# A change to a kernel

A Trainium2 kernel in raw Bass. Each change is traced through the code before it is run; then its result is given, and at the end why.

## The inputs

From the reference program:

~~~python
kernel_name = 'mk_vit_tower_postln_d1_tok_img2048_r4_b4a069'
~~~

The reference program's inputs, by name, type and shape:

~~~text
x: float32 [8, 256, 64, 2]
L0_tok_log_dt: float32 [256]
L0_tok_log_w_real: float32 [256, 64]
L0_tok_w_imag: float32 [256, 64]
L0_attn_w_qkv: float32 [1536, 512]
L0_attn_wo: float32 [512, 512]
L0_attn_lambda_q1: float32 [32]
L0_attn_lambda_q2: float32 [32]
L0_attn_lambda_k1: float32 [32]
L0_attn_lambda_k2: float32 [32]
L0_attn_gamma: float32 [512]
L0_attn_beta: float32 [512]
L0_ffn_gate_w: float32 [64, 512]
L0_ffn_gu_w: float32 [64, 256, 512]
L0_ffn_dp_w: float32 [64, 512, 128]
L0_ffn_sh_gate_w: float32 [128, 512]
L0_ffn_sh_up_w: float32 [128, 512]
L0_ffn_sh_down_w: float32 [512, 128]
L0_ffn_sh_gate1_w: float32 [1, 512]
~~~

## The kernel

This version passes the check below. Parts that the changes do not touch are left out, as marked.

~~~python
import concourse.bass as bass
from concourse import mybir
from contextlib import ExitStack
import math
import numpy as np
F32 = mybir.dt.float32
F32R = mybir.dt.float32r
BF16 = mybir.dt.bfloat16
I32 = mybir.dt.int32
U32 = mybir.dt.uint32
ACT = mybir.ActivationFunctionType
ALU = mybir.AluOpType
AX = mybir.AxisListType
P = 128
BATCH, SEQ, MODES, LEN = 8, 256, 64, 512
TOK = BATCH * SEQ
TILES = TOK // P
FCH = LEN // P
FINE = 64
COARSE = LEN // FINE
ROUND = 1.5 * 2.0 ** 23
TURN = 6.2831845
INV_TURN = 1.0 / (2.0 * math.pi)
CONST = {}
def const_table():
    parts = {}
# ... lines 27 to 35 left out
    for name, f in (("q", scaler), ("k", np.float32(1))):
        c = np.concatenate([cos, cos], 1) * f
        s = np.concatenate([-sin, sin], 1) * f
        for u in range(2):
# ... lines 40 to 46 stand in the diff
    parts["phase_v"] = (0.25 - 0.25 * half)[:, None]
    parts["phase_a"] = (0.25 + 0.25 * half)[:, None]
    parts["phase_b"] = (0.50 + 0.25 * half)[:, None]
    parts["minus_half"] = np.full((P, 1), -0.5)
# ... lines 51 to 57 left out
class Steps:
    def __init__(self, sem):
        self.sem, self.start, self.n = sem, 0, 0
# ... lines 61 to 64 left out
    def wait(self, engine, n=None):
        engine.wait_ge(self.sem, self.start + (self.n if n is None else n))
def bc(ap, axis, n):
    a = ap.unsqueeze(axis)
    shape = list(a.shape)
    shape[axis] = n
    return a.to_broadcast(shape)
def tok_phase(nc, w_qkv, wq, wq_loaded, c_in, log_dt, lwr, wim, consts_in, consts, hT):
    HB = 16
    NB = SEQ // HB
    with ExitStack() as ctx:
        sb = lambda n, s, d=F32: ctx.enter_context(nc.sbuf_tensor("a_" + n, s, d))
        sem = lambda n: ctx.enter_context(nc.semaphore("a_" + n))
# ... lines 78 to 80 left out
        dt, ew, dr, di, ti, e, th, rs, rc, s_, c_, qr, qi, tmp = [sm[:, i, :] for i in range(14)]
        tmpb, w2, wi2, er, ei = ldt[:], lw[:], tmp, th, dt
        U = sb("U", [P, 4, SEQ, COARSE])
        mag, ta, tb, work = [U[:, i] for i in range(4)]
        A, B = sb("A", [P, SEQ, COARSE]), sb("B", [P, SEQ, COARSE])
        EV = sb("EV", [P, SEQ, FINE])
        tT, t2, kk, V = [U[:, i].rearrange("p (t h x) a -> p t h (x a)", t=2, h=HB) for i in range(4)]
# ... lines 88 to 92 left out
        angle, phased, rounded, residue, sine = sem("angle"), sem("phased"), sem("rounded"), sem("residue"), sem("sine")
        v_ready, g2_ready, g_ready, products, evac = sem("v"), sem("g2"), sem("g"), sem("products"), sem("evac")
        exps_in, exps = sem("exps_in"), sem("exps")
        g1_free, b_steps = sem("g1"), sem("coarse_b")
        cst = lambda n: consts[:, CONST[n][0]:CONST[n][0] + CONST[n][1]]
        EB = 32
        with nc.Block() as block:
            @block.sync
            def _(sp):
                sp.dma_start(ldt[:], log_dt.partition_broadcast(P)).then_inc(loaded, 16)
                halves = (slice(0, P // 2), slice(P // 2, P))
                for half in halves:
                    sp.dma_start(lw[half, :], lwr).then_inc(loaded, 16)
                    sp.dma_start(wi[half, :], wim).then_inc(loaded, 16)
                sp.dma_start(consts[:], consts_in).then_inc(loaded, 16)
                for half in halves:
                    for r in range(2):
                        sp.dma_start(C[half, r], c_in[r]).then_inc(c_loaded, 16)
                loads_weights(sp, w_qkv, wq, 0).then_inc(wq_loaded, 16)
            @block.gpsimd
            def _(pool):
# ... lines 114 to 120 stand in the diff
                nc.gpsimd.tensor_tensor(bt, ta, bc(qi, 2, COARSE), ALU.mult).then_inc(b_steps, 1)
                pool.wait_ge(b_steps, 2)
                nc.gpsimd.tensor_tensor(B[:], B[:], bt, ALU.subtract).then_inc(b_steps, 1)
# ... lines 124 to 126 left out
                with nc.gpsimd.Fori(0, NB // 2) as i:
                    for par in range(2):
# ... lines 129 to 135 stand in the diff
            def _(dve):
                st = Steps(dve_s)
                V_ = nc.vector
                def do(ins, wait=True):
                    st.inc(ins)
                    if wait:
                        st.wait(dve)
# ... lines 143 to 192 left out
                dve.wait_ge(exps, SEQ // EB)
                with V_.Fori(0, NB // 2) as i:
                    for par in range(2):
                        n = i * 2 + par
                        hs = bass.ds(n * HB, HB)
                        dve.wait_ge(rounded, n + 1)
                        V_.scalar_tensor_tensor(kk[:, par], kk[:, par], ROUND, t2[:, par], ALU.subtract, ALU.subtract).then_inc(residue, 1)
                        dve.wait_ge(products, n)
                        V_.tensor_tensor(G[:, par], bc(C[:, 0, hs], 2, COARSE), bc(A[:, hs], 3, BATCH), ALU.mult).then_inc(g1_free, 1)
# ... lines 202 to 205 left out
                        V_.tensor_tensor(V[:, par], kk[:, par], EV[:, hs], ALU.mult).then_inc(v_ready, 1)
            @block.scalar
            def _(act):
# ... lines 209 to 213 left out
                A_.activation(e, dr, ACT.Exp, scale=-1.0).then_inc(act_s, 1)
# ... lines 215 to 252 left out
            def _(pe):
                pe.sem_inc(products, 1)
                pe.sem_inc(evac, 1)
                with nc.tensor.Fori(0, NB // 2) as i:
                    for par in range(2):
                        n = i * 2 + par
                        pe.wait_ge(g_ready, n + 2)
                        pe.wait_ge(v_ready, n + 2)
                        pe.wait_ge(evac, n)
                        for h in range(HB):
                            for odd in range(2):
                                ins = nc.tensor.matmul(ps[64 * odd:64 * odd + 64, par, h], V[:, par, h],
                                                       G[:, par, h].rearrange("p (j o) c -> p o j c", o=2)[:, odd],
                                                       start=True, stop=True)
                        ins.then_inc(products, 1)
# ... lines 268 to 270 left out
def attention_phase(nc, hT, y, wq, wq_loaded, w_qkv, lambdas, consts):
    UN = 2 * HEADS
    with ExitStack() as ctx:
        sb = lambda n, s, d=F32: ctx.enter_context(nc.sbuf_tensor("b_" + n, s, d))
        sem = lambda n: ctx.enter_context(nc.semaphore("b_" + n))
        pb = lambda n, s: ctx.enter_context(nc.psum_tensor("b_" + n, s, F32))
        cst = lambda n: consts[:, CONST[n][0]:CONST[n][0] + CONST[n][1]]
        W = [wq, sb("wk", [P, FCH, LEN]), sb("wv", [P, FCH, LEN])]
# ... lines 279 to 306 left out
        def walk(engine, slot):
            for j in range(LAG):
                slot(0, 0, j)
            with engine.Fori(0, BATCH // 2 - 1) as i:
                for j in range(LAG, HEAD_PAIRS):
                    slot(i * 2, 0, j)
                for j in range(HEAD_PAIRS):
                    slot(i * 2 + 1, 1, j)
                for j in range(LAG):
                    slot(i * 2 + 2, 0, j)
            for j in range(LAG, HEAD_PAIRS):
                slot(BATCH - 2, 0, j)
            for j in range(HEAD_PAIRS + LAG):
                slot(BATCH - 1, 1, j)
# ... lines 321 to 330 left out
        with nc.Block() as block:
            @block.sync
            def _(sp):
                for x in (1, 2):
                    load = loads_weights(sp, w_qkv, W[x], x)
                    load.then_inc(wkv_loaded[x - 1], 16)
                    if x == 1:
                        for i, l in enumerate(lambdas):
                            sp.dma_start(lam[:, i, :], l.partition_broadcast(P)).then_inc(lam_loaded, 16)
# ... lines 340 to 364 left out
                V_.tensor_copy(maskb[:, 0:P], cst("before")).then_inc(setup, 1)
# ... lines 366 to 498 left out
            def _(pe):
# ... lines 500 to 525 left out
                def scores(m, j, g, par):
# ... lines 527 to 534 left out
                    T_.matmul(out, identb[:], bc(mask, 1, 2), start=False, stop=True, skip_group_check=True).then_inc(s_scores, 1)
                def slot(c, par, j):
                    now, mixed, turned = behind(c, par, j, 0), behind(c, par, j, 2), behind(c, par, j, LAG)
                    begin, mid, end = pieces(PE_PIECES, c, j)
# ... lines 539 to 593 left out
PE_PIECES, DVE_PIECES, ACT_PIECES = {}, {}, {(0, START): [("take",)]}
# ... lines 595 to 608 left out
        put(PE_PIECES, PLAN["turns"][_n][_i], "turn", *divmod(_n, 2), _i)
EXPERTS, TOPK, INTER = 64, 8, 128
# ... lines 611 to 616 stand in the diff
        sem = lambda n: ctx.enter_context(nc.semaphore("c_" + n))
        pb = lambda n, s: ctx.enter_context(nc.psum_tensor("c_" + n, s, F32))
        cst = lambda n: consts[:, CONST[n][0]:CONST[n][0] + CONST[n][1]]
        Wo = sb("Wo", [P, FCH, LEN])
# ... lines 621 to 629 left out
        hs = sb("hs", [P, 2, FCH, P])
        z = sb("z", [P, LEN])
        zT = sb("zT", [P, FCH, P])
        h1 = sb("h1", [P, LEN])
        h1T = sb("h1T", [P, FCH, P])
        bn, mv, rstd = sb("bn", [P, 6]), sb("mv", [P, 2]), sb("rstd", [P, 2])
        top, topi, topf = sb("top", [P, TOPK]), sb("topi", [P, TOPK], U32), sb("topf", [P, TOPK])
        negtop, wsum = sb("negtop", [P, 1]), sb("wsum", [P, 2])
        onehot, picked = sb("onehot", [P, TOPK, EXPERTS]), sb("picked", [P, TOPK, EXPERTS])
# ... lines 639 to 655 stand in the diff
        rooted, h1_kept, h1_turned, h1_taken, joint = (sem(n) for n in ("root", "h1_kept", "h1_turned", "h1_taken", "joint"))
        s_ex, s_w8, counted, i_turned, i_taken, down, ended = (
            sem(n) for n in ("ex", "w8", "counted", "i_turned", "i_taken", "down", "ended"))
        h1_stored, listed = [sem("h1_stored0"), sem("h1_stored1")], [sem("listed0"), sem("listed1")]
        passed, passed_p, passed_s = sem("passed"), sem("passed_pool"), sem("passed_sync")
        LOADS = 16 * 3
        FIRST, LAST, RAMP = -1, TILES + 2, 5
        def walk(engine, step):
            turns = (TILES - 2 - (FIRST + RAMP)) // 2
            for c in range(FIRST, FIRST + RAMP):
                step(0, c)
            with engine.Fori(0, turns) as i:
                for c in (FIRST + RAMP, FIRST + RAMP + 1):
                    step(i * 2, c)
            for c in range(FIRST + RAMP + 2 * turns, LAST + 1):
                step(0, c)
        def tile(base, c, off):
            n = c + off
            if isinstance(base, int) and not 0 <= n < TILES:
                return None
            return base + n, n % 2, (not isinstance(base, int)) or n >= 2
        with nc.Block() as block:
            @block.sync
            def _(sp):
                sp.dma_start(Wo[:], d["wo"].rearrange("(j p) n -> p j n", p=P)).then_inc(loaded, 16)
                for i, n in enumerate(("gamma", "beta")):
                    for u in range(2):
# ... lines 683 to 694 stand in the diff
                    if late:
                        sp.wait_ge(h1_stored[par], (n - par) * 8)
                    sp.dma_start(h1_out[:, bass.ds(n, 1)], y[:, bass.ds(n, 1)]).then_inc(h1_stored[par], 16)
                store(0, 0, False)
                store(1, 1, False)
                with nc.sync.Fori(1, TILES // 2) as i:
                    for par in range(2):
# ... lines 702 to 714 stand in the diff
                        pool.wait_ge(s_ln, n * LN + 3)
                        nc.gpsimd.tensor_tensor(rstd[:, 1:2], rstd[:, 0:1], cst("minus_half"), ALU.pow).then_inc(rooted, 1)
                    if t := tile(base, c, -2):
                        n, par, _ = t
                        pool.wait_ge(s_rk, n * RK + RK)
                        pool.sem_inc(passed_p, 1)
# ... lines 721 to 727 stand in the diff
            @block.vector
            def _(dve):
                V_ = nc.vector
                st = Steps(setup)
                def do(s, ins, wait=True, alone=False):
                    s.inc(ins)
                    if wait:
                        s.wait(dve)
                    if alone:
                        dve.sem_inc(passed, 1)
                do(st, V_.tensor_copy(beforeb[:], cst("before")), False)
# ... lines 739 to 745 stand in the diff
                dve.sem_inc(passed, 1)
                for t in range(TILES):
                    do(st, V_.bn_aggr(tok_mv[:, t], bna[:, t]), False)
                assert st.n == TOKEN_STATS
                st.wait(dve)
# ... lines 751 to 766 left out
                def step(base, c):
                    if t := tile(base, c, -2):
# ... lines 769 to 772 left out
                        dve.sem_inc(passed, 1)
# ... lines 774 to 778 left out
                        do(q, V_.tensor_tensor(onehot[:], bc(cst("experts"), 1, TOPK), bc(topf[:], 2, EXPERTS), ALU.is_equal))
# ... lines 780 to 815 left out
                    if t := tile(base, c, -2):
# ... lines 817 to 819 left out
                        kept = lambda x: x[:, bass.ds(n * TOPK, TOPK)]
                        dve.wait_ge(counted, n + 1)
                        do(q, V_.tensor_tensor(R[:], pC[:, 0:EXPERTS], carry, ALU.add))
# ... lines 823 to 833 stand in the diff
                        assert q.n == RK
                        V_.tensor_scalar(kept(rw), kept(rw), wsum[:, 1:2], None, ALU.mult)
                    if t := tile(base, c, 0):
# ... lines 837 to 851 left out
            def _(act):
                A_ = nc.scalar
                def residual(n, par, late):
                    if late:
                        act.wait_ge(joined, n - 1)
                    A_.activation(hs[:, par], hT[:, :, bass.ds(n * P, P)], ACT.Copy).then_inc(hs_taken, 1)
                def step(base, c):
                    first = isinstance(base, int)
                    if t := tile(base, c, -1):
# ... lines 861 to 864 left out
                        A_.activation(h1[:], y[:, bass.ds(n, 1)].rearrange("p o n -> p (o n)"), ACT.Copy).then_inc(h1_kept, 1)
                    if t := tile(base, c, -2):
# ... lines 867 to 874 left out
                        A_.activation(rw[:, bass.ds(n * TOPK, TOPK)], top[:], ACT.Exp, bias=negtop[:], accum_out=wsum[:, 0:1]).then_inc(s_w8, 1)
# ... lines 876 to 882 left out
                    if t := tile(base, c, -1):
# ... lines 884 to 887 left out
                        A_.activation(h1T[:].rearrange("p j n -> p (j n)"), pX[:], ACT.Copy).then_inc(h1_taken, 1)
# ... lines 889 to 896 left out
            def _(pe):
# ... lines 898 to 900 left out
                T_.matmul(pC[:, 0:2 * TILES], cst("group"), tok_mv[:].rearrange("p t a -> p (t a)"), start=True, stop=True).then_inc(group, 1)
                pe.wait_ge(setup, SPREAD)
                T_.matmul(pC[:, 0:TILES], cst("group"), diff[:], start=True, stop=True).then_inc(group, 1)
                pe.wait_ge(loaded, LOADS)
                def step(base, c):
                    first = isinstance(base, int)
# ... lines 907 to 933 left out
                    if t := tile(base, c, -2):
# ... lines 935 to 939 left out
                        T_.matmul(pC[:, EXPERTS:2 * EXPERTS], onesb[:], chosen[:], start=True, stop=True).then_inc(counted, 1)
# ... lines 941 to 958 left out
                walk(T_, step)
TOKEN_STATS = 3 + 3 * TILES
# ... lines 961 to 972 stand in the diff
    with ExitStack() as ctx:
        sb = lambda n, s, dt=F32: ctx.enter_context(nc.sbuf_tensor("d_" + n, s, dt))
        sem = lambda n: ctx.enter_context(nc.semaphore("d_" + n))
# ... lines 976 to 990 stand in the diff
        X = sb("X", [P, RING, LEN])
        XT = sb("XT", [P, 2, LEN])
# ... lines 993 to 1000 stand in the diff
        st_s = sem("setup")
        listg, turned, ready = [sem("list_rows0"), sem("list_rows1")], sem("rows_turned"), sem("tables")
        wl = [sem(f"weights{u}") for u in range(RING)]
        xl = [sem(f"gathered{u}") for u in range(RING)]
# ... lines 1005 to 1020 stand in the diff
        with nc.Block() as block:
            @block.vector
            def _(dve):
                V_ = nc.vector
                st = Steps(st_s)
                def do(ins, wait=True):
                    st.inc(ins)
                    if wait:
                        st.wait(dve)
                do(V_.tensor_scalar(nt[:], keep["counts"], 1.0 / P, (P - 1.0) / (2 * P), ALU.mult, ALU.add))
# ... lines 1031 to 1034 left out
                while s < EXPERTS:
                    do(V_.tensor_copy(cum[:, 1 - a, 0:s], cum[:, a, 0:s]), False)
# ... lines 1037 to 1044 stand in the diff
                for g in range(2):
                    do(V_.tensor_scalar(behind[:, g], incl, tt[:, g:g + 1], None, ALU.is_le), False)
                st.wait(dve)
                do(V_.tensor_tensor(picked[:, 0], behind[:], bc(nt[:], 1, 2), ALU.mult), False)
                do(V_.tensor_tensor(picked[:, 1], behind[:], bc(used[:], 1, 2), ALU.mult), False)
# ... lines 1050 to 1062 stand in the diff
                do(V_.tensor_scalar(livef[:, 1:2], livef[:, 0:1], ROUND, ROUND, ALU.add, ALU.subtract))
                do(V_.tensor_copy(live[:], livef[:, 1:2]), False)
                dve.wait_ge(turned, 1)
                for i, bank in enumerate(table_banks):
                    do(V_.tensor_copy(tab[:, i], bank), False)
                for g in range(2):
# ... lines 1069 to 1075 stand in the diff
                    dve.wait_ge(s_ex, t + 1)
                    if not (isinstance(t, int) and t < 2):
# ... lines 1078 to 1085 left out
                def out(t, u, late=True):
                    dve.wait_ge(dn, t + (1 + RING))
# ... lines 1088 to 1113 stand in the diff
            def _(pool):
                G_ = nc.gpsimd
                pool.wait_ge(st_s, ROWS)
                rows_view = d["lists"].rearrange("(r n) a -> r (n a)", n=P)
                for g in range(2):
                    G_.indirect_dma_start(rows[:, g], None, rows_view,
                                          bass.IndirectOffsetOnAxis(ap=rowi[:, g:g + 1], axis=0)).then_inc(listg[g], 16)
# ... lines 1121 to 1140 stand in the diff
                turn_of(SURE, 0)
                with G_.Fori(SURE // 2, TURNS // 2) as i:
                    with G_.If(i * 2 < end + 1):
# ... lines 1144 to 1155 stand in the diff
                        e = sp.value_load(tab[0:1, 0, bass.ds(t, 1)], min_val=0, max_val=EXPERTS - 1)
                        new = sp.value_load(tab[0:1, 1, bass.ds(t, 1)], min_val=0, max_val=1)
                        at = sp.value_load(tab[0:1, 2, bass.ds(t, 1)], min_val=0, max_val=RING - 1)
                        if not head:
# ... lines 1160 to 1178 stand in the diff
                def x_evac(t, u):
                    act.wait_ge(xt, t + 1)
                    A_.activation(XT[:, u % 2], pX[:, u % 2], ACT.Copy).then_inc(xte, 1)
# ... lines 1182 to 1188 left out
                def turn_of(i, head=False):
                    for u in range(RING):
                        t = i * RING + u
                        x_evac(t + 1, (u + 1) % RING)
                        exps(t, u)
                        if not (head and u == 0):
                            i_evac(t - 1, (u - 1) % RING)
                act.wait_ge(ready, 1)
                end = last_turn(act)
# ... lines 1198 to 1202 left out
            def _(pe):
                T_ = nc.tensor
                pe.wait_ge(st_s, ROWS)
# ... lines 1206 to 1209 left out
                for g in range(2):
                    pe.wait_ge(st_s, ROWS + 7 + g)
                    T_.transpose(pX[:, 0, g * P:(g + 1) * P], rowsf[:, g], ident).then_inc(turned, 1)
                pe.wait_ge(ready, 1)
                pe.sem_inc(dn, RING)
                def x_turn(t, u):
                    pe.wait_ge(xl[u], ((t - u) * PER + 16))
# ... lines 1217 to 1220 left out
                    ins.then_inc(xt, 1)
# ... lines 1222 to 1235 left out
                def down(t, u, at):
                    pe.wait_ge(ite, t + 1)
                    if not (isinstance(t, int) and t < 2):
                        pe.wait_ge(yr, t - 1)
                    T_.matmul(pY[:, u % 2], interT[:, u % 2],
                              W[:, bass.ds(at, 1), FCH * 2 * INTER:WCOLS].rearrange("p o n -> p (o n)"), start=True, stop=True).then_inc(dn, 1)
                def place(t):
                    return pe.value_load(tab[0:1, 2, bass.ds(t, 1)], min_val=0, max_val=RING - 1)
                def turn_of(i, head=False):
                    for u in range(RING):
                        t = i * RING + u
                        x_turn(t + 1, (u + 1) % RING)
                        gate_up(t, u, place(t))
                        if not (head and u < 2):
                            down(t - 2, (u - 2) % RING, place(t - 2))
                        if not (head and u == 0):
                            i_turn(t - 1, (u - 1) % RING)
                end = last_turn(pe)
                x_turn(0, 0)
                turn_of(0, head=True)
                walk(T_, turn_of, end)
                for u in (RING - 2, RING - 1):
                    t = end * RING + u
# ... lines 1259 to 1306 stand in the diff
                    if wait:
                        st.wait(dve)
# ... lines 1309 to 1316 stand in the diff
                    V_.tensor_copy(sta[:, par, 5:6], acc[:, par, 0:1]).then_inc(used, 1)
                    do(V_.bn_stats(bn[:], acc[:, par]))
                    dve.sem_inc(passed_v, 1)
                    do(V_.bn_aggr(sta[:, par, 0:2], bn[:]))
                    do(V_.tensor_scalar(sta[:, par, 2:3], sta[:, par, 1:2], EPS, None, ALU.add))
                    do(V_.reciprocal(sta[:, par, 3:4], sta[:, par, 2:3]))
                    dve.wait_ge(root, n + 1)
                    do(V_.scalar_tensor_tensor(sta[:, par, 5:6], sta[:, par, 0:1], -1.0, sta[:, par, 4:5], ALU.mult, ALU.mult), False)
                    assert st.n == PE_
# ... lines 1326 to 1331 left out
            def _(act):
                def tile(n, par, head):
                    act.wait_ge(sv, n * PE_ + (TOPK + 5))
                    nc.scalar.activation(sta[:, par, 4:5], sta[:, par, 3:4], ACT.Sqrt).then_inc(root, 1)
                    act.wait_ge(sv, n * PE_ + PE_)
                    if not head:
                        act.wait_ge(stored[par], (n - par) * 8)
                    nc.scalar.activation(o[:, par], acc[:, par], ACT.Identity, bias=sta[:, par, 5:6], scale=sta[:, par, 4:5]).then_inc(outr, 1)
                tile(0, 0, True)
                tile(1, 1, True)
                with nc.scalar.Fori(1, TILES // 2) as i:
                    tile(i * 2, 0, False)
                    tile(i * 2 + 1, 1, False)
# ... lines 1345 to 1364 stand in the diff
        tok_phase(nc, d["w_qkv"], wq, wq_loaded, d["c"], d["log_dt"], d["log_w_real"], d["w_imag"], d["consts"], consts_sb, hT)
        y = ctx.enter_context(nc.sbuf_tensor("y", [P, TILES, LEN], F32))
# ... lines 1367 to 1396 left out
~~~

## The check

Each version is built for the chip and then run in the instruction-level simulator with its race detector on. The run must end, and the outputs must be finite and agree with the reference within bounds. A version can fail by a data race, a semaphore race, a deadlock, NaN or inf, wrong values, a read of memory that it has not written, or a refusal by the build. The simulator fills memory that was never written with NaN and refuses most reads of bytes that still belong to an earlier tile.

## Change 1, to the kernel above

~~~diff
--- before.py
+++ after.py
@@ -40,7 +40,8 @@
             parts[f"cos_{name}{u}"] = c[u * P:(u + 1) * P]
             parts[f"sin_{name}{u}"] = s[u * P:(u + 1) * P]
     row = lambda v: np.broadcast_to(np.asarray(v, np.float64), (P, len(v)))
-    parts["fine"] = row(np.arange(FINE))
+    parts["count"] = row(np.arange(P))
+    parts["choice"] = p[:, None] * 8 + np.arange(8)[None, :]
     parts["coarse"] = row(np.arange(COARSE) * FINE)
     parts["experts"] = row(np.arange(64))
     half = (p >= 64) * 1.0
@@ -114,7 +115,7 @@
                 pool.wait_ge(dve_s, 3)
                 for i in range(SEQ // EB):
                     hs = slice(i * EB, (i + 1) * EB)
-                    nc.gpsimd.tensor_tensor(EV[:, hs], bc(dr[:, hs], 2, FINE), bc(cst("fine"), 1, EB), ALU.mult).then_inc(exps_in, 1)
+                    nc.gpsimd.tensor_tensor(EV[:, hs], bc(dr[:, hs], 2, FINE), bc(cst("count")[:, 0:FINE], 1, EB), ALU.mult).then_inc(exps_in, 1)
                 bt = G2[:].rearrange("p t h a c -> p (t h a c)").rearrange("p (s a) -> p s a", a=COARSE)
                 pool.wait_ge(dve_s, SCALED)
                 nc.gpsimd.tensor_tensor(B[:], tb, bc(qr, 2, COARSE), ALU.mult).then_inc(b_steps, 1)
@@ -129,7 +130,7 @@
                         n = i * 2 + par
                         hs = bass.ds(n * HB, HB)
                         pool.wait_ge(phased, n + 1)
-                        nc.gpsimd.tensor_tensor(tT[:, par], bc(di[:, hs], 2, FINE), bc(cst("fine"), 1, HB), ALU.mult).then_inc(angle, 1)
+                        nc.gpsimd.tensor_tensor(tT[:, par], bc(di[:, hs], 2, FINE), bc(cst("count")[:, 0:FINE], 1, HB), ALU.mult).then_inc(angle, 1)
                         pool.wait_ge(g_ready, n + 1)
                         nc.gpsimd.tensor_tensor(G2[:, par], bc(C[:, 1, hs], 2, COARSE), bc(B[:, hs], 3, BATCH), ALU.mult).then_inc(g2_ready, 1)
             @block.vector
@@ -611,6 +612,7 @@
 EPS = 1e-5
 UP, GATE, GATE1 = 64, 192, 320
 JOINT = 321
+SPARE = 128
 def mix_phase(nc, hT, y, keep, d, consts):
     with ExitStack() as ctx:
         sb = lambda n, s, dt=F32: ctx.enter_context(nc.sbuf_tensor("c_" + n, s, dt))
@@ -639,17 +641,18 @@
         chosen = sb("chosen", [P, EXPERTS], BF16)
         R = sb("R", [P, EXPERTS])
         posf, pos = sb("posf", [P, TOPK]), sb("pos", [P, 2, TOPK], I32)
-        tok = sb("tok", [P, TILES], I32)
-        tokc = sb("tokc", [P, 2, 1], I32)
+        entry = sb("entry", [P, TILES * TOPK], I32)
+        entryc = sb("entryc", [P, 2, TOPK], I32)
         ex, rc, inter = sb("ex", [P, INTER + 1]), sb("rc", [P, 2, INTER + 1]), sb("inter", [P, INTER])
         interT = sb("interT", [P, INTER])
         beforeb, onesb = sb("beforeb", [P, P], BF16), sb("onesb", [P, P], BF16)
-        zero = sb("zero", [P, EXPERTS * TOK // P], I32)
+        empty = sb("empty", [P, EXPERTS * TOK // P], I32)
+        pad = sb("pad", [SPARE // TOPK, LEN])
         pA = pb("pA", [P, 2, LEN])
         pZ, pX, pR, pC, pI, pD = (pb(n, [P, LEN]) for n in ("pZ", "pX", "pR", "pC", "pI", "pD"))
-        rw, ranks, experts, carry = keep["rw"], keep["ranks"], keep["experts"], keep["counts"]
+        rw, carry = keep["rw"], keep["counts"]
         loaded, gb_loaded, setup, group, grooted = sem("loaded"), sem("gb_loaded"), sem("setup"), sem("group"), sem("group_rstd")
-        zeroed, listed0, spared = sem("zeroed"), sem("list_zero"), sem("spare_zero")
+        emptied, listed0, padded = sem("emptied"), sem("list_empty"), sem("padded")
         s_z, s_ln, s_rt, s_si, s_rk = (sem("dve_" + n) for n in ("z", "norm", "route", "silu", "rank"))
         Z, LN, RT, SI, RK = 2, 4, 6, 4, 7
         z_turned, z_taken, hs_taken, joined = sem("z_turned"), sem("z_taken"), sem("hs_taken"), sem("wo")
@@ -683,12 +686,11 @@
                         sp.dma_start(gb[:, i, u], d[n].rearrange("(u p a) -> u p a", p=P, a=2)[u]).then_inc(gb_loaded, 16)
                 sp.dma_start(Wj[:], d["w_joint"].rearrange("(j p) n -> p j n", p=P)).then_inc(loaded, 16)
                 sp.dma_start(Wd[:], d["sh_down"]).then_inc(loaded, 16)
-                sp.wait_ge(zeroed, 1)
-                sp.dma_start(d["lists"].rearrange("(p n) a -> p (n a)", p=P), zero[:]).then_inc(listed0, 16)
-                sp.wait_ge(listed0, 16)
-                spare = d["slots"].rearrange("(t p) n -> p t n", p=P)[:, TOK * TOPK // P:]
-                sp.dma_start(spare, bc(zero[:, 0:LEN].bitcast(F32), 1, EXPERTS)).then_inc(spared, 16)
-                h1_out = d["h1"].rearrange("(t p) n -> p t n", p=P)
+                sp.wait_ge(emptied, 2)
+                sp.dma_start(d["lists"][0:EXPERTS * TOK].rearrange("(p n) a -> p (n a)", p=P), empty[:]).then_inc(listed0, 16)
+                sp.dma_start(d["lists"][EXPERTS * TOK:].rearrange("n a -> a n"), empty[0:1, 0:P]).then_inc(listed0, 16)
+                sp.dma_start(d["h1"][TOK:, :], pad[:]).then_inc(padded, 16)
+                h1_out = d["h1"][0:TOK, :].rearrange("(t p) n -> p t n", p=P)
                 def store(n, par, late):
                     sp.wait_ge(s_ln, n * LN + LN)
                     sp.sem_inc(passed_s, 1)
@@ -702,13 +704,15 @@
                         store(i * 2 + par, par, True)
                 for par in range(2):
                     sp.wait_ge(h1_stored[par], 16 * TILES // 2)
-                sp.wait_ge(spared, 16)
+                sp.wait_ge(padded, 16)
             @block.gpsimd
             def _(pool):
-                nc.gpsimd.memset(zero[:], 0).then_inc(zeroed, 1)
+                nc.gpsimd.tensor_scalar(empty[:].rearrange("p (t s) -> p t s", s=P), bc(cst("count"), 1, EXPERTS * TOK // P // P),
+                                        float(TOK * TOPK), None, ALU.add).then_inc(emptied, 1)
+                nc.gpsimd.memset(pad[:], 0).then_inc(emptied, 1)
                 pool.wait_ge(setup, GVAR)
                 nc.gpsimd.tensor_tensor(grstd[:], gvar[:], cst("minus_half").to_broadcast([P, TILES]), ALU.pow).then_inc(grooted, 1)
-                pool.wait_ge(listed0, 16)
+                pool.wait_ge(listed0, 32)
                 def step(base, c):
                     if t := tile(base, c, 0):
                         n, _, _ = t
@@ -721,7 +725,7 @@
                         for k in range(TOPK):
                             nc.gpsimd.indirect_dma_start(
                                 d["lists"], bass.IndirectOffsetOnAxis(ap=pos[:, par, k:k + 1], axis=0),
-                                tokc[:, par], None).then_inc(listed[par], 16)
+                                entryc[:, par, k:k + 1], None).then_inc(listed[par], 16)
                 walk(nc.gpsimd, step)
                 for par in range(2):
                     pool.wait_ge(listed[par], 16 * TOPK * TILES // 2)
@@ -739,7 +743,7 @@
                 do(st, V_.tensor_copy(onesb[:], cst("ones")), False)
                 do(st, V_.memset(carry, 0.0), False)
                 for t in range(TILES):
-                    do(st, V_.tensor_scalar(tok[:, t:t + 1], cst("lane"), float(P * t), None, ALU.add), False)
+                    do(st, V_.tensor_scalar(entry[:, t * TOPK:(t + 1) * TOPK], cst("choice"), float(P * TOPK * t), None, ALU.add), False)
                 for t in range(TILES):
                     do(st, V_.bn_stats(bna[:, t], y[:, t]), False)
                 st.wait(dve)
@@ -823,11 +827,9 @@
                         do(q, V_.tensor_tensor(carry, pC[:, EXPERTS:2 * EXPERTS], carry, ALU.add), False)
                         do(q, V_.tensor_tensor(picked[:], onehot[:], bc(R[:], 1, TOPK), ALU.mult))
                         do(q, V_.tensor_reduce(posf[:], picked[:], AX.X, ALU.add))
-                        V_.tensor_copy(kept(ranks), posf[:])
-                        V_.tensor_copy(kept(experts), topf[:])
                         if late:
                             dve.wait_ge(listed[par], (n - par) * 8 * TOPK)
-                        do(q, V_.tensor_copy(tokc[:, par], tok[:, bass.ds(n, 1)]), False)
+                        do(q, V_.tensor_copy(entryc[:, par], kept(entry)), False)
                         dve.wait_ge(s_w8, n + 1)
                         do(q, V_.reciprocal(wsum[:, 1:2], wsum[:, 0:1]), False)
                         do(q, V_.scalar_tensor_tensor(pos[:, par], topf[:], float(TOK), posf[:], ALU.mult, ALU.add))
@@ -961,12 +963,10 @@
 SPREAD, GVAR = TOKEN_STATS + 4, TOKEN_STATS + 5
 def keeps(nc, ctx):
     sb = lambda n, s, dt=F32: ctx.enter_context(nc.sbuf_tensor("k_" + n, s, dt))
-    return dict(rw=sb("rw", [P, TILES * TOPK])[:], ranks=sb("ranks", [P, TILES * TOPK])[:],
-                experts=sb("experts", [P, TILES * TOPK])[:], slots=sb("slots", [P, TILES * TOPK])[:], counts=sb("counts", [P, EXPERTS])[:])
+    return dict(rw=sb("rw", [P, TILES * TOPK])[:], counts=sb("counts", [P, EXPERTS])[:])
 MAX_TILES = TOK * TOPK // P + EXPERTS
 RING = 8
-PAIRS = TILES * TOPK
-EACH = PAIRS // (TOK * TOPK // P // RING)
+LAG_STORE = 12
 WCOLS = FCH * 2 * INTER + LEN
 def expert_phase(nc, keep, d, consts):
     NT = MAX_TILES
@@ -976,15 +976,15 @@
         pb = lambda n, s: ctx.enter_context(nc.psum_tensor("d_" + n, s, F32))
         cst = lambda n: consts[:, CONST[n][0]:CONST[n][0] + CONST[n][1]]
         ident = cst("ident")
-        nt, cum, first, used = sb("nt", [P, EXPERTS]), sb("cum", [P, 2, EXPERTS]), sb("first", [P, EXPERTS]), sb("used", [P, EXPERTS])
+        nt, cum, used = sb("nt", [P, EXPERTS]), sb("cum", [P, 2, EXPERTS]), sb("used", [P, EXPERTS])
         behind, picked = sb("behind", [P, 2, EXPERTS]), sb("picked", [P, 2, 2, EXPERTS])
         et, bt, tt, new, ring, ringf = (sb(n, [P, 2]) for n in ("et", "bt", "tt", "new", "ring", "ringf"))
         rowf = sb("rowf", [P, 2])
         rowi = sb("rowi", [P, 2], I32)
         rows = sb("rows", [P, 2, P], I32)
         rowsf = sb("rowsf", [P, 2, P])
-        idx = sb("idx", [P, 2 * P], I32)
-        idxc = sb("idxc", [P, 2, RING], I32)
+        dest, source, sourcef = sb("dest", [P, 2 * P], I32), sb("source", [P, 2 * P], I32), sb("sourcef", [P, 2 * P])
+        destc, sourcec = sb("destc", [P, 2, RING], I32), sb("sourcec", [P, 2, RING], I32)
         livef, live = sb("livef", [1, 2]), sb("live", [1, 1], I32)
         tab = sb("tab", [1, 3, 2 * P], I32)
         W = sb("W", [P, RING, WCOLS])
@@ -993,8 +993,6 @@
         ex, inter = sb("ex", [P, INTER]), sb("inter", [P, 2, INTER])
         interT = sb("interT", [P, 2, INTER])
         Y = sb("Y", [P, RING, LEN])
-        oneh = sb("oneh", [P, EACH, EXPERTS])
-        base = sb("base", [P, EACH])
         pX, pG, pY = pb("pX", [P, 2, LEN]), pb("pG", [P, 2, LEN]), pb("pY", [P, 2, LEN])
         pI = pb("pI", [P, LEN])
         table_banks = [b[0:1, n, 0:2 * P] for b, n in ((pG, 0), (pG, 1), (pY, 0))]
@@ -1005,16 +1003,15 @@
         yl = [sem(f"stored{u}") for u in range(RING)]
         xt, xte, gu, s_ex, s_r, s_in = sem("xt"), sem("xt_evac"), sem("gate_up"), sem("ex"), sem("rc"), sem("inter")
         it, ite, dn, yr = sem("it"), sem("it_evac"), sem("down"), sem("y_ready")
-        idxs, passed, s_pos = sem("idx_copied"), sem("passed"), sem("positions")
-        passed_sp = sem("passed_sync")
+        sources, dests, passed = sem("sources_copied"), sem("dests_copied"), sem("passed")
         PER = 16 // RING
         HALF = (RING - 1.0) / (2 * RING)
         SURE, TURNS = TOK * TOPK // P // RING, NT // RING
         def last_turn(engine):
             return engine.value_load(live[0:1, 0:1], min_val=SURE - 1, max_val=TURNS - 1)
-        def walk(engine, turn_of, end, sure=None):
+        def walk(engine, turn_of, end):
             with engine.Fori(1, SURE) as i:
-                (sure or turn_of)(i)
+                turn_of(i)
             with engine.Fori(SURE, TURNS) as i:
                 with engine.If(i < end + 1):
                     turn_of(i)
@@ -1037,8 +1034,6 @@
                     do(V_.tensor_tensor(cum[:, 1 - a, s:], cum[:, a, s:], cum[:, a, 0:EXPERTS - s], ALU.add))
                     a, s = 1 - a, 2 * s
                 incl = cum[:, a]
-                do(V_.tensor_tensor(first[:], incl, nt[:], ALU.subtract))
-                do(V_.tensor_scalar(first[:], first[:], float(P), None, ALU.mult))
                 for g in range(2):
                     do(V_.tensor_scalar(tt[:, g:g + 1], cst("lane"), float(P * g), None, ALU.add), False)
                 st.wait(dve)
@@ -1050,13 +1045,14 @@
                 do(V_.tensor_reduce(et[:], behind[:], AX.X, ALU.add))
                 do(V_.tensor_reduce(bt[:], picked[:, 0], AX.X, ALU.add), False)
                 do(V_.tensor_reduce(ring[:], picked[:, 1], AX.X, ALU.add), False)
-                do(V_.tensor_scalar(et[:], et[:], float(EXPERTS - 1), None, ALU.min))
+                st.wait(dve)
                 do(V_.tensor_tensor(new[:], tt[:], bt[:], ALU.is_equal), False)
                 do(V_.tensor_tensor(tt[:], tt[:], bt[:], ALU.subtract), False)
                 do(V_.tensor_scalar(ringf[:], ring[:], 1.0 / RING, -HALF, ALU.mult, ALU.add))
                 do(V_.scalar_tensor_tensor(rowf[:], et[:], float(TOK // P), tt[:], ALU.mult, ALU.add), False)
                 do(V_.tensor_scalar(ringf[:], ringf[:], ROUND, ROUND, ALU.add, ALU.subtract))
-                do(V_.tensor_scalar(rowi[:], rowf[:], float(EXPERTS * TOK // P - 1), None, ALU.min), False)
+                do(V_.tensor_scalar(rowi[:], rowf[:], float(EXPERTS * TOK // P), None, ALU.min), False)
+                do(V_.tensor_scalar(et[:], et[:], float(EXPERTS - 1), None, ALU.min), False)
                 do(V_.scalar_tensor_tensor(ring[:], ringf[:], -float(RING), ring[:], ALU.mult, ALU.add))
                 assert st.n == ROWS, st.n
                 do(V_.tensor_scalar(livef[:, 0:1], incl[0:1, EXPERTS - 1:], 1.0 / RING, -1.0 / RING - HALF, ALU.mult, ALU.add))
@@ -1069,7 +1065,9 @@
                     dve.wait_ge(listg[g], 16)
                     do(V_.tensor_copy(rowsf[:, g], rows[:, g]))
                 dve.wait_ge(turned, 3)
-                do(V_.tensor_copy(idx[:], pX[:, 0, 0:2 * P]))
+                do(V_.tensor_copy(dest[:], pX[:, 0, 0:2 * P]), False)
+                do(V_.tensor_scalar(sourcef[:], pX[:, 0, 0:2 * P], 1.0 / TOPK, -(TOPK - 1.0) / (2 * TOPK), ALU.mult, ALU.add))
+                do(V_.tensor_scalar(source[:], sourcef[:], ROUND, ROUND, ALU.add, ALU.subtract))
                 V_.tensor_copy(tt[:, 0:1], tt[:, 1:2]).then_inc(ready, 1)
                 def silu(t, u):
                     w = u % 2
@@ -1088,26 +1086,15 @@
                     if late:
                         dve.wait_ge(yl[u], (t - u) * PER)
                     V_.tensor_copy(Y[:, u], pY[:, u % 2]).then_inc(yr, 1)
-                def place(i):
-                    pairs = bass.ds(i * EACH, EACH)
-                    V_.tensor_tensor(oneh[:], bc(cst("experts"), 1, EACH), bc(keep["experts"][:, pairs], 2, EXPERTS), ALU.is_equal).then_inc(s_pos, 1)
-                    dve.wait_ge(s_pos, i * 4 + 1)
-                    V_.tensor_tensor(oneh[:], oneh[:], bc(first[:], 1, EACH), ALU.mult).then_inc(s_pos, 1)
-                    dve.wait_ge(s_pos, i * 4 + 2)
-                    V_.tensor_reduce(base[:], oneh[:], AX.X, ALU.add).then_inc(s_pos, 1)
-                    dve.wait_ge(s_pos, i * 4 + 3)
-                    V_.tensor_tensor(keep["slots"][:, pairs], keep["ranks"][:, pairs], base[:], ALU.add).then_inc(s_pos, 1)
-                def turn_of(i, head=False, placing=False):
+                def turn_of(i, head=False):
                     for u in range(RING):
                         t = i * RING + u
                         silu(t, u)
                         if not (head and u < 2):
                             out(t - 2, (u - 2) % RING, late=not head)
-                        if placing and u == RING // 2:
-                            place(i)
                 end = last_turn(dve)
-                turn_of(0, True, placing=True)
-                walk(V_, turn_of, end, lambda i: turn_of(i, placing=True))
+                turn_of(0, True)
+                walk(V_, turn_of, end)
                 for u in (RING - 2, RING - 1):
                     out(end * RING + u, u)
             @block.gpsimd
@@ -1121,20 +1108,32 @@
                 for g in range(2):
                     pool.wait_ge(listg[g], 16)
                 pool.wait_ge(ready, 1)
-                def turn_of(i, par, head=False):
-                    G_.tensor_copy(idxc[:, par], idx[:, bass.ds(i * RING, RING)]).then_inc(idxs, 1)
-                    pool.wait_ge(idxs, i + 1)
+                def gather(t, u, par, head=False):
+                    if not head:
+                        pool.wait_ge(xt, t - (RING - 1))
+                        pool.sem_inc(passed, 1)
+                    G_.indirect_dma_start(X[:, u], None, d["h1"],
+                                          bass.IndirectOffsetOnAxis(ap=sourcec[:, par, u:u + 1], axis=0)).then_inc(xl[u], 16)
+                def scatter(t, u, par):
+                    pool.wait_ge(yr, t + 1)
+                    pool.sem_inc(passed, 1)
+                    b = (u - LAG_STORE) % RING
+                    G_.indirect_dma_start(d["choices"], bass.IndirectOffsetOnAxis(ap=destc[:, par, u:u + 1], axis=0),
+                                          Y[:, b], None, bounds_check=TOK * TOPK - 1, oob_is_err=False).then_inc(yl[b], 16)
+                def turn_of(i, par, first=0):
+                    G_.tensor_copy(sourcec[:, par], source[:, bass.ds(i * RING, RING)]).then_inc(sources, 1)
+                    pool.wait_ge(sources, i + 1)
+                    if first < RING:
+                        G_.tensor_copy(destc[:, par, first:], dest[:, bass.ds(i * RING + (first - LAG_STORE), RING - first)]).then_inc(dests, 1)
+                        pool.wait_ge(dests, i)
                     pool.sem_inc(passed, 1)
                     for u in range(RING):
-                        t = i * RING + u
-                        if not head:
-                            pool.wait_ge(xt, t - (RING - 1))
-                            pool.sem_inc(passed, 1)
-                        G_.indirect_dma_start(X[:, u], None, d["h1"],
-                                              bass.IndirectOffsetOnAxis(ap=idxc[:, par, u:u + 1], axis=0)).then_inc(xl[u], 16)
+                        gather(i * RING + u, u, par, head=isinstance(i, int) and i == 0)
+                        if u >= first:
+                            scatter(i * RING + (u - LAG_STORE), u, par)
                 end = last_turn(pool)
-                turn_of(0, 0, True)
-                turn_of(1, 1)
+                turn_of(0, 0, first=RING)
+                turn_of(1, 1, first=LAG_STORE - RING)
                 with G_.Fori(1, SURE // 2) as i:
                     turn_of(i * 2, 0)
                     turn_of(i * 2 + 1, 1)
@@ -1144,12 +1143,21 @@
                         turn_of(i * 2 + 1, 1)
                     with G_.If(i * 2 < end):
                         turn_of(i * 2 + 2, 0)
+                rest = 2 * RING - LAG_STORE
                 for u in range(RING):
                     pool.wait_ge(xl[u], end * 16 + 32)
+                    pool.sem_inc(passed, 1)
+                G_.tensor_copy(destc[:, 0, 0:rest], dest[:, bass.ds(end * RING + (RING - rest), rest)]).then_inc(dests, 1)
+                pool.wait_ge(dests, end + 2)
+                pool.sem_inc(passed, 1)
+                for u in range(rest):
+                    scatter(end * RING + (RING - rest + u), u, 0)
+                for u in range(RING):
+                    pool.wait_ge(yl[u], end * 16 + 16)
+                    pool.sem_inc(passed, 1)
             @block.sync
             def _(sp):
                 sp.wait_ge(ready, 1)
-                yv = d["slots"].rearrange("(t p) n -> p t n", p=P)
                 def turn_of(i, head=False):
                     for u in range(RING):
                         t = i * RING + u
@@ -1160,19 +1168,9 @@
                             sp.wait_ge(dn, t + 1)
                         sp.dma_start(W[:, bass.ds(at, 1)].rearrange("p o n -> p (o n)"),
                                      d["w_experts"][bass.ds(e, 1)].rearrange("o p n -> p (o n)"), cond=new).then_inc(wl[u], 16)
-                        if not head:
-                            store(t - RING, u)
-                def store(t, u):
-                    sp.wait_ge(yr, t + 1)
-                    sp.dma_start(yv[:, bass.ds(t, 1)].rearrange("p o n -> p (o n)"), Y[:, u]).then_inc(yl[u], 16)
                 end = last_turn(sp)
                 turn_of(0, True)
                 walk(nc.sync, turn_of, end)
-                for u in range(RING):
-                    store(end * RING + u, u)
-                for u in range(RING):
-                    sp.wait_ge(yl[u], end * 16 + 16)
-                    sp.sem_inc(passed_sp, 1)
             @block.scalar
             def _(act):
                 A_ = nc.scalar
@@ -1259,48 +1257,26 @@
                     if u == RING - 1:
                         i_turn(t, u)
                     down(t, u, place(t))
-ROWS = 4 + 12 + 2 + 4 + 13
+ROWS = 4 + 12 + 4 + 13
 def combine_phase(nc, y, keep, d, out, consts):
     with ExitStack() as ctx:
         sb = lambda n, s, dt=F32: ctx.enter_context(nc.sbuf_tensor("e_" + n, s, dt))
         sem = lambda n: ctx.enter_context(nc.semaphore("e_" + n))
         Gt = sb("G", [P, 2, TOPK, LEN])
-        posi = sb("posi", [P, TILES * TOPK], I32)
-        posc = sb("posc", [P, 2, TOPK], I32)
         rwc = sb("rwc", [P, 2, TOPK])
         acc = sb("acc", [P, 2, LEN])
         o = sb("o", [P, 2, LEN])
         bn, sta = sb("bn", [P, 6]), sb("sta", [P, 2, 6])
-        s_posi, s_posc, passed, passed_v = sem("posi"), sem("posc"), sem("passed"), sem("passed_v")
-        got = [sem(f"got{i}") for i in range(2 * TOPK)]
+        passed_v = sem("passed")
+        got = [sem("got0"), sem("got1")]
         sv, root, outr = sem("steps"), sem("root"), sem("out_ready")
         stored = [sem("stored0"), sem("stored1")]
         used = sem("used")
         PE_ = TOPK + 6
         with nc.Block() as block:
-            @block.gpsimd
-            def _(pool):
-                G_ = nc.gpsimd
-                pool.wait_ge(s_posi, 1)
-                def tile(n, par, head):
-                    if not head:
-                        pool.wait_ge(used, n - 1)
-                        pool.sem_inc(passed, 1)
-                    G_.tensor_copy(posc[:, par], posi[:, bass.ds(n * TOPK, TOPK)]).then_inc(s_posc, 1)
-                    pool.wait_ge(s_posc, n + 1)
-                    pool.sem_inc(passed, 1)
-                    for k in range(TOPK):
-                        G_.indirect_dma_start(Gt[:, par, k], None, d["slots"],
-                                              bass.IndirectOffsetOnAxis(ap=posc[:, par, k:k + 1], axis=0)).then_inc(got[par * TOPK + k], 16)
-                tile(0, 0, True)
-                tile(1, 1, True)
-                with G_.Fori(1, TILES // 2) as i:
-                    tile(i * 2, 0, False)
-                    tile(i * 2 + 1, 1, False)
             @block.vector
             def _(dve):
                 V_ = nc.vector
-                V_.tensor_copy(posi[:], keep["slots"][:, 0:TILES * TOPK]).then_inc(s_posi, 1)
                 st = Steps(sv)
                 def do(ins, wait=True):
                     st.inc(ins)
@@ -1309,8 +1285,8 @@
                 def tile(n, par, head):
                     st.start, st.n = n * PE_, 0
                     do(V_.tensor_copy(rwc[:, par], keep["rw"][:, bass.ds(n * TOPK, TOPK)]))
+                    dve.wait_ge(got[par], (n - par) * 8 + 16)
                     for k in range(TOPK):
-                        dve.wait_ge(got[par * TOPK + k], (n - par) * 8 + 16)
                         before = y[:, bass.ds(n, 1)].rearrange("p o n -> p (o n)") if k == 0 else acc[:, par]
                         do(V_.scalar_tensor_tensor(acc[:, par], Gt[:, par, k], rwc[:, par, k:k + 1], before,
                                                    ALU.mult, ALU.add))
@@ -1345,20 +1321,31 @@
             @block.sync
             def _(sp):
                 ov = out.rearrange("b (u p) n -> p (b u) n", p=P)
-                with nc.sync.Fori(0, TILES // 2) as i:
+                choices = d["choices"].rearrange("(t p k) n -> p t k n", p=P, k=TOPK)
+                def load(n, par):
+                    sp.dma_start(Gt[:, par], choices[:, bass.ds(n, 1)].rearrange("p o k n -> p (o k) n")).then_inc(got[par], 16)
+                def store(n, par):
+                    sp.wait_ge(outr, n + 1)
+                    sp.dma_start(ov[:, bass.ds(n, 1)].rearrange("p o n -> p (o n)"), o[:, par]).then_inc(stored[par], 16)
+                load(0, 0)
+                load(1, 1)
+                with nc.sync.Fori(0, TILES // 2 - 1) as i:
                     for par in range(2):
                         n = i * 2 + par
-                        sp.wait_ge(outr, n + 1)
-                        sp.dma_start(ov[:, bass.ds(n, 1)].rearrange("p o n -> p (o n)"), o[:, par]).then_inc(stored[par], 16)
+                        sp.wait_ge(used, n + 1)
+                        load(n + 2, par)
+                        store(n, par)
+                for par in range(2):
+                    store(TILES - 2 + par, par)
                 for par in range(2):
                     sp.wait_ge(stored[par], 16 * TILES // 2)
 def build(nc, d, out):
     with ExitStack() as ctx:
         consts_sb = ctx.enter_context(nc.sbuf_tensor("consts_sb", [P, d["consts"].shape[1]], F32))
         keep = keeps(nc, ctx)
-        d["lists"] = nc.dram_tensor("lists", (EXPERTS * TOK, 1), I32, kind="Internal").ap()
-        d["h1"] = nc.dram_tensor("h1", (TOK, LEN), F32, kind="Internal").ap()
-        d["slots"] = nc.dram_tensor("slots", (MAX_TILES * P, LEN), F32, kind="Internal").ap()
+        d["lists"] = nc.dram_tensor("lists", (EXPERTS * TOK + P, 1), I32, kind="Internal").ap()
+        d["h1"] = nc.dram_tensor("h1", (TOK + SPARE // TOPK, LEN), F32, kind="Internal").ap()
+        d["choices"] = nc.dram_tensor("choices", (TOK * TOPK, LEN), F32, kind="Internal").ap()
         hT = ctx.enter_context(nc.sbuf_tensor("hT", [P, FCH, TOK], F32))
         wq = ctx.enter_context(nc.sbuf_tensor("wq", [P, FCH, LEN], F32))
         wq_loaded = ctx.enter_context(nc.semaphore("wq_loaded"))
~~~

### Trace

1. Hunks in order.
 - Constants: `fine` (64 wide) becomes `count` (128) plus `choice` (8); two Pool readers now use `cst("count")[:, 0:FINE]`.
 - Mix: `tok/tokc/zero` become `entry/entryc/empty/pad`; semaphores `emptied`, `listed0`, `padded`; `lists` gains 128 entries, `h1` gains 16 rows; two copies into `ranks`/`experts` go.
 - `keeps`: three buffers leave.
 - Expert: `first`, `oneh`, `base`, `place` go; `dest/source/sourcef/destc/sourcec` come; `et` clamp moves; ROWS loses 2; Pool both gathers and scatters `Y` into `choices`; Sync loses its stores.
 - Combine: Pool gathers become Sync loads from `choices`; `got` shrinks to two semaphores.

2. Constants. `count[0:64]` equals the old `fine`. `choice` is p*8+k; `p` is used by the old `half` line as a 1-D array, so `p[:, None]` is legal. These hold.

3. Mix fill. `empty` viewed as [128, 8, 128] gets 16384 + s, since 1024/128 = 8. Both Pool writes raise `emptied`, and Sync waits for 2. Two DMAs add 32 to `listed0`, and Pool waits for 32, the full total, so no partial count can satisfy it. The tail write is 128 entries from `empty[0:1, 0:P]`. `pad` is [16, 512] for 128/8 = 16 rows, and Sync waits `padded` 16 before the block ends.

4. Mix entries. `entry` holds 1024t + 8p + k, which is token*8 + k. Its 16 writes replace 16 writes of `tok`, so TOKEN_STATS = 51 stands. `entryc[:, par]` is written after `listed[par]` reaches (n-par)*64, which is 8 scatters of 16 for each earlier tile of that parity. The removed copies had no increment, so RK = 7 stands. Pool sources `entryc[:, par, k:k+1]`, one int per partition.

5. Expert step count. After `cum`: two `tt`, two `behind` = 4. Then `picked` 2, three reduces, `new`, `tt`, `ringf`, `rowf`, `ringf`, `rowi`, `et`, `ring` = 13. ROWS = 4+12+4+13 matches. Is `rowf` read too early by `rowi`? The second `ringf` step waits for every earlier count, including `rowf`. The `et` clamp follows `rowf`, and its input was waited for at the reduce. PE's ROWS+7+g: `livef` 2, `live` 1, `tab` 3, then `rowsf` as 7 and 8. Correct.

6. Row values. A dead tile has unclamped `et` = 64, so `rowf` is at least 1024 and `rowi` becomes 1024, the last row of a 1025-row view. `source`: (8n+k)/8 - 7/16 lies within 7/16 of n, so it rounds to n. Fillers 16384..16511 give rows 2048..2063, all in the padded `h1` of 2064 rows. `dest` is fp32 PSUM cast to int32, exact below 2^24. `dest` and `source` are waited for before `ready`.

7. Scatter indices. SURE = 16, TURNS = 24. Turn 0 has first=8: no scatter, no `dests`. Turn 1 has first=4: copies `dest[0:4]`, `dests` = 1, wait 1; scatters t = 0..3 from b = (u-12)%8 = 0..3. Turn 2 copies `dest[4:12]`, wait 2; scatters 4..11. Pool runs turns 0..end+1: with end = 15 the unconditional `turn_of(SURE, 0)` is turn 16 and `If(16 < 16)` is skipped. The last turn scatters up to (end+1)*8+7-12 = end*8+3. `rest` = 4 covers end*8+4..end*8+7. The `dests` wait of end+2 matches end+1 copies plus one. Complete.

8. Reuse of `sourcec` and `destc`. Turn i rewrites the parity of turn i-2. Turn i-1's last gather waited `xt` >= (i-1)*8, so PE consumed all gathers of turn i-2. Turn i-1's last scatter is t = 8i-13, waiting `yr` >= 8i-12; DVE's `out(8i-13)` had waited `yl` for scatter 8i-21, the last of turn i-2. Ordered.

9. Tail reuse. Does the last `destc[:, 0, 0:rest]` copy overwrite indices still in use? When end is odd, turn end+1 has parity 0; its scatters u = 0..3 are end*8-4..end*8-1, while `yr` vouches only up to scatter end*8-5. So `yl` does not cover them. What precedes the copy is `pool.wait_ge(xl[u], end*16 + 32)` for all eight slots, i.e. all end+2 gathers per slot. Gather 7 is issued on the same Pool queue after scatters 0..3. The Trainium skill's DMA page says SWDGE posts +1 from all 16 engines and that each semaphore write lands after every earlier write of its engine; a later descriptor's completion also implies earlier reads ended. It also says SWDGE descriptors are built by the Q7 cores, which must take the indices then. By that rule the indices are finished with. Whether the race detector credits this queue order is not printed, so a residual risk stays, only for odd end.

10. Deadlock. `out(t)` waits for scatter t-8, issued after gather t+4, which needs `xt` >= t-3; that is PE step t-5 or so, which does not depend on `out(t)`. Scatter t-8 also needs `yr` t-7, an earlier output. No cycle. At the end, `yl[u]` >= end*16+16 is end+1 scatters of 16 per slot. Correct.

11. Removed waits. Sync kept `sp.wait_ge(dn, t + 1)` for weight slots; its `yr` and `yl` waits moved to Pool. Every (token, choice) is listed once, so `choices` is wholly written; fillers exceed `bounds_check=16383` and are dropped. The Pool tail waits for all stores before combine reads.

12. Combine. Loads 0 and 1, then n = 0..13 load n+2 after `used` >= n+1, raised after all eight reads of `Gt[:, par]`. `got[par]` for n = 2 waits 32, two loads; the second is issued only after the first was consumed. Stores 0..13 plus 14 and 15 give 8 per parity, 128 = 16*16/2. PE_ counts are unchanged.

13. Space. Mix gains about 0.45 + 0.06 + 2 KiB plus 288 bytes of constants, less 1536 bytes of `keep`: small, and the total cannot be formed.

14. Weighing. Counts, indices and values close. The riskiest new access is the tail write of `destc`, closed by the `xl` waits through queue order. The forecast is a pass, with a data race as the main alternative.

Verdict before the run: it passes the check (chance of passing: 70 in 100).

### Result

The version passed the check.

## Why change 1 passed

A near version failed with a data race:

~~~text
RaceCondition: Single-core race (core 0)
WRITE(choices) without proper synchronization with prior op WRITE(choices) that updates d_stored4 to 320, but this WRITE only waited on d_stored4 >= 304. Both are SDMA packets (numbered per (queue, engine) ring, over the whole run, in the order their producers registered them): prior is packet #454 on SWDGE queue 0 (qPoolDynamic) engine 0; current is packet #457 on SWDGE queue 0 (qPoolDynamic) engine 0: same ring (engine 0), but no packet from #454 up to (not including) #457 carries DMB or WB, and a bit on the later packet itself orders nothing before it. Remedy: DMB or WB on the earlier packe [cut]
[cut]
~~~

From that version to this one:

~~~diff
--- before.py
+++ after.py
@@ -688,5 +688,6 @@
                 sp.dma_start(Wd[:], d["sh_down"]).then_inc(loaded, 16)
                 sp.wait_ge(emptied, 2)
-                sp.dma_start(d["lists"].rearrange("(p n) a -> p (n a)", p=P), empty[:]).then_inc(listed0, 16)
+                sp.dma_start(d["lists"][0:EXPERTS * TOK].rearrange("(p n) a -> p (n a)", p=P), empty[:]).then_inc(listed0, 16)
+                sp.dma_start(d["lists"][EXPERTS * TOK:].rearrange("n a -> a n"), empty[0:1, 0:P]).then_inc(listed0, 16)
                 sp.dma_start(d["h1"][TOK:, :], pad[:]).then_inc(padded, 16)
                 h1_out = d["h1"][0:TOK, :].rearrange("(t p) n -> p t n", p=P)
@@ -712,5 +713,5 @@
                 pool.wait_ge(setup, GVAR)
                 nc.gpsimd.tensor_tensor(grstd[:], gvar[:], cst("minus_half").to_broadcast([P, TILES]), ALU.pow).then_inc(grooted, 1)
-                pool.wait_ge(listed0, 16)
+                pool.wait_ge(listed0, 32)
                 def step(base, c):
                     if t := tile(base, c, 0):
@@ -1045,5 +1046,5 @@
                 do(V_.tensor_reduce(bt[:], picked[:, 0], AX.X, ALU.add), False)
                 do(V_.tensor_reduce(ring[:], picked[:, 1], AX.X, ALU.add), False)
-                do(V_.tensor_scalar(et[:], et[:], float(EXPERTS - 1), None, ALU.min))
+                st.wait(dve)
                 do(V_.tensor_tensor(new[:], tt[:], bt[:], ALU.is_equal), False)
                 do(V_.tensor_tensor(tt[:], tt[:], bt[:], ALU.subtract), False)
@@ -1051,5 +1052,6 @@
                 do(V_.scalar_tensor_tensor(rowf[:], et[:], float(TOK // P), tt[:], ALU.mult, ALU.add), False)
                 do(V_.tensor_scalar(ringf[:], ringf[:], ROUND, ROUND, ALU.add, ALU.subtract))
-                do(V_.tensor_scalar(rowi[:], rowf[:], float(EXPERTS * TOK // P - 1), None, ALU.min), False)
+                do(V_.tensor_scalar(rowi[:], rowf[:], float(EXPERTS * TOK // P), None, ALU.min), False)
+                do(V_.tensor_scalar(et[:], et[:], float(EXPERTS - 1), None, ALU.min), False)
                 do(V_.scalar_tensor_tensor(ring[:], ringf[:], -float(RING), ring[:], ALU.mult, ALU.add))
                 assert st.n == ROWS, st.n
@@ -1342,5 +1344,5 @@
         consts_sb = ctx.enter_context(nc.sbuf_tensor("consts_sb", [P, d["consts"].shape[1]], F32))
         keep = keeps(nc, ctx)
-        d["lists"] = nc.dram_tensor("lists", (EXPERTS * TOK, 1), I32, kind="Internal").ap()
+        d["lists"] = nc.dram_tensor("lists", (EXPERTS * TOK + P, 1), I32, kind="Internal").ap()
         d["h1"] = nc.dram_tensor("h1", (TOK + SPARE // TOPK, LEN), F32, kind="Internal").ap()
         d["choices"] = nc.dram_tensor("choices", (TOK * TOPK, LEN), F32, kind="Internal").ap()
~~~

A live tile must be the only writer of its rows of `choices`. The easiest place to break this is a dead tile in the last turn, which is still gathered and scattered. There all 64 `behind` flags are 1, so `et` is 64 and `tt` minus `bt` is 0 or more.

The passing code forms `rowf` from the unclamped `et`, so it is at least 64*16 = 1024. `rowi` is then cut to 1024, the extra row that `empty[0:1, 0:P]` fills with 16384 to 16511. `bounds_check=TOK * TOPK - 1` drops all of these.

The near version clamped `et` to 63 first, so a dead tile took row 1008 or later: expert 63's own list again. Its real entries were scattered a second time to the same rows of `choices`.

The message shows this as WRITE against WRITE on `choices`. The prior write takes `d_stored4` to 320, the 20th store of slot 4, which is tile 156. The later write had waited only for 304. The other tile is not named; it is likely a dead one just after. The five hunks supply the spare row, its fill and wait, and the moved clamp.

The rule, that two DMA writes to the same bytes need a completion wait between them, is in the message and in the Trainium skill's DMA page.

The trace in hindsight. The forecast was right. Step 6 decided it: `et` = 64 and `rowi` = 1024, with step 11 adding that the fillers are dropped. Neither says what this prevents, a dead tile scattering expert 63's entries twice. Step 9 rested on queue order for the `destc` tail copy. The pass shows that the checker accepts it if `end` was odd; tile 156 lies in turn 19, so `end` = 19 is likely but not printed. The chip is not run. Step 13 left the space total open; the build accepted it.

To carry over. When padded tiles begin to scatter through an index list, check which list row each padded tile reads after every clamp, and that the row holds only entries that the bounds check drops.
